# A change to a kernel

A Trainium2 kernel in raw Bass. Each change is traced through the code before it is run; then its result is given, and at the end why.

## The inputs

From the reference program:

~~~python
kernel_name = 'mk_flamingo_gated_d2_seqx_r4_58bd3a'
~~~

The reference program's inputs, by name, type and shape:

~~~text
x: float32 [8, 100, 512]
ctx_2048: float32 [8, 361, 512]
g_xattn: float32 [2]
g_ffn: float32 [2]
L0_xattn_wq: float32 [512, 2048]
L0_xattn_wk: float32 [512, 512]
L0_xattn_wv: float32 [512, 512]
L0_xattn_wo: float32 [2048, 512]
L0_xattn_wk_ctx: float32 [512, 512]
L0_xattn_wv_ctx: float32 [512, 512]
L0_xattn_q_norm_w: float32 [128]
L0_xattn_k_norm_w: float32 [128]
L0_ffn_w_fc: float32 [1280, 512]
L0_ffn_w_proj: float32 [512, 1280]
L1_xattn_Wq: float32 [512, 512]
L1_xattn_bq: float32 [512]
L1_xattn_Wkv: float32 [512, 1024]
L1_xattn_bkv: float32 [1024]
L1_xattn_Wp: float32 [512, 512]
L1_xattn_bp: float32 [512]
L1_ffn_gate_w: float32 [16, 512]
L1_ffn_w1: float32 [16, 512, 352]
L1_ffn_w2: float32 [16, 352, 512]
L1_ffn_sw1: float32 [1, 512, 352]
L1_ffn_sw2: float32 [1, 352, 512]
~~~

## The kernel

This version passes the check below. Parts that the changes do not touch are left out, as marked.

~~~python
from contextlib import ExitStack
import concourse.bass as bass
from concourse import mybir
F32 = mybir.dt.float32
F32R = mybir.dt.float32r
BF16 = mybir.dt.bfloat16
ALU = mybir.AluOpType
ACT = mybir.ActivationFunctionType
AX = mybir.AxisListType.X
NB, T, D = 8, 100, 512
SC = 361
KC = D // 128
# ... lines 13 to 15 left out
HQ, HKV, HD = 16, 4, 128
# ... lines 17 to 28 left out
NE, EH = 16, 352
# ... lines 30 to 36 left out
def layer0_attention(nc, env, x, ctxT, wq, wk, wv, wo, wkc, wvc, qw, kw, cos, sin, gates):
    X, ident, gate = env["X"], env["ident"], env["gate"]
    with ExitStack() as ctx:
        def sb(name, shape, dt=F32):
            return ctx.enter_context(nc.sbuf_tensor("a_" + name, shape, dt))
        def ps(name, shape, dt=F32):
            return ctx.enter_context(nc.psum_tensor("a_" + name, shape, dt))
        def sem(name):
            return ctx.enter_context(nc.semaphore("a_" + name))
        wq_sb = sb("wq", [128, KC, HQ * HD])
        wk_sb, wv_sb = sb("wk", [128, KC, HKV * HD]), sb("wv", [128, KC, HKV * HD])
        wkc_hl, wvc_hl = sb("wkc", [128, 2, KC, HKV * HD], F32R), sb("wvc", [128, 2, KC, HKV * HD], F32R)
# ... lines 49 to 54 stand in the diff
        cos_sb, sin_sb = sb("cos", [T, HD]), sb("sin", [T, HD])
        qw_sb, kw_sb = sb("qw", [T, HD]), sb("kw", [128, HD])
# ... lines 57 to 76 left out
        wkc_raw = v_sb[:]
# ... lines 78 to 80 left out
        pT = [ps(f"pT{i}", [128, 512]) for i in range(2)]
        pR = [ps(f"pR{i}", [128, 512]) for i in range(2)]
# ... lines 83 to 89 stand in the diff
        var_ready, std_ready, xn_ready = sem("var_ready"), sem("std_ready"), sem("xn_ready")
        piece_full = sem("piece_full")
# ... lines 92 to 105 left out
        SLOT = {0: XT, 1: 1, 3: 2, 5: 3, 7: 4, 9: 5, 11: 6, 13: 7, 15: 8}
        START = (("q", 0), ("q", 1), ("v", VS), ("q", 2), ("v", V0), ("q", 3), ("v", V0 + 1), ("v", V0 + 2))
# ... lines 108 to 119 stand in the diff
                sp.wait_ge(turn_full, TURNS * b - TURNS + 8)
                sp.dma_start(ctx_raw, ctxT[b]).then_inc(ctx_in, 16)
        @block.gpsimd
        def _(pool):
            make_identity(pool, nc, ident, const_ready)
            nc.gpsimd.memset(mask[:], 0.0)
            nc.gpsimd.memset(identb[:], 0.0)
            pool.drain()
            nc.gpsimd.affine_select(out=mask[:], in_=mask[:], compare_op=ALU.is_ge, fill=NEG, base=0,
                                    pattern=[[-1, T]], channel_multiplier=1)
            nc.gpsimd.affine_select(out=identb[:], in_=identb[:], compare_op=ALU.not_equal, fill=1.0, base=0,
                                    pattern=[[-1, T]], channel_multiplier=1).then_inc(mask_ready, 1)
        @block.tensor
        def _(pe):
            def piece(u, j, first=False):
# ... lines 135 to 141 left out
                if j == XT:
                    pe.wait_ge(xn_ready, u + 1)
                    for c in range(KC):
                        mm = nc.tensor.transpose(out[:, c * T:(c + 1) * T], xn[:, c * 128:(c + 1) * 128],
                                                 ident[0:T, 0:T])
# ... lines 147 to 162 left out
                if j < KS:
                    pe.wait_ge(wq_in, 16)
                    rhs = [wq_sb[:, c, (j - 1) * 512:j * 512] for c in range(KC)]
                else:
                    w_sb, w_in = (wk_sb, wk_in) if j == KS else (wv_sb, wv_in)
# ... lines 168 to 172 left out
            def turns_and_values(b):
                pe.wait_ge(piece_dve, DVEP * b + KS)
                for what, g in START:
# ... lines 176 to 179 left out
                    for r in range(REP):
                        h = REP * g + r
                        mm = nc.tensor.transpose(pT[g % 2][:, r * T:(r + 1) * T], qr[:, h * HD:(h + 1) * HD],
                                                 ident[0:T, 0:T])
                    mm.then_inc(turn_full, 1)
                pe.wait_ge(k_scaled, b + 1)
                for g in range(HKV):
                    pe.wait_ge(turn_free, TURNS * b + 4 + g + 1)
                    for c in range(4):
                        n = ROWS0[c]
                        mm = nc.tensor.transpose(pT[g % 2][:, OFF0[c]:OFF0[c] + n], kr[0:n, c, g * HD:(g + 1) * HD],
                                                 ident[0:n, 0:n])
# ... lines 192 to 201 left out
            def turn_probs(b, h):
                pe.wait_ge(p_ready, HQ * b + h + 1)
                pe.wait_ge(turn_free, TURNS * b + 8 + h + 1)
                for c in range(4):
                    n = ROWS0[c]
                    mm = nc.tensor.transpose(pT[h % 2][0:n, c * T:(c + 1) * T], P[:, h % 3, OFF0[c]:OFF0[c] + n],
                                             ident[0:T, 0:T])
# ... lines 209 to 240 left out
            pe.sem_inc(pv_full, 2)
# ... lines 242 to 248 left out
        @block.scalar
        def _(act):
# ... lines 251 to 257 left out
            def context_hi(u):
                act.wait_ge(ctx_in, 16 * (u + 1))
# ... lines 260 to 263 left out
            def batch(b, more):
                for what, g in START:
                    if what == "v":
                        if g == VS:
                            act.wait_ge(piece_dve, DVEP * b + DVEP)
                            nc.scalar.activation(qsr[:], qss[:], ACT.Sqrt, bias=eps_rms[0:T, :])
                            nc.scalar.activation(ksr[:], kss[:], ACT.Sqrt, bias=eps_rms[:, :]).then_inc(sqrt_done, 1)
# ... lines 271 to 281 left out
                for i in range(HQ + 2):
                    if i < HQ:
                        act.wait_ge(nm_ready, HQ * b + i + 1)
                        nc.scalar.activation(P[:, i % 3, :], pS[i % 2][0:T, 0:KEYS0], ACT.Exp, bias=nm[:, i:i + 1],
# ... lines 286 to 290 left out
                    if i >= 2:
# ... lines 292 to 294 left out
                            act.wait_ge(pv_full, HKV * b + h // REP + 1)
                        nc.scalar.copy(PTs[:, h // REP % 2, :, h % REP * T:(h % REP + 1) * T],
# ... lines 297 to 312 stand in the diff
        @block.vector
        def _(dve):
            def normalise(b):
                nc.vector.tensor_scalar(xn[:], X[0:T, b, :], mv[:, b, 0:1], rstd[:, b, :], ALU.subtract, ALU.mult)\
# ... lines 317 to 324 left out
            def rotate(dst, j, c_ap, s_ap):
# ... lines 326 to 334 left out
                nc.vector.tensor_tensor(dst, t1[:], t2[:], ALU.add).then_inc(piece_dve, 1)
# ... lines 336 to 358 left out
            def batch(b, more):
                dve.wait_ge(sqrt_done, b + 1)
                nc.vector.reciprocal(kscale[:], ksr[:])
                nc.vector.reciprocal(qscale[:], qsr[:])
# ... lines 363 to 375 left out
                for i in range(HQ + 5):
# ... lines 377 to 382 left out
                    if 1 <= i <= HQ:
                        h = i - 1
                        dve.wait_ge(exp_done, 2 + HQ * b + h + 1)
                        nc.vector.reciprocal(rden[:, h:h + 1], den[:, h:h + 1])
# ... lines 387 to 400 left out
                                                  pV[:, 0:REP * T].rearrange("p (r t) -> p r t", r=REP))\
                                .then_inc(av_done, 1)
# ... lines 403 to 408 stand in the diff
            nc.vector.memset(eps_rms[:], HD * EPS_RMS)
# ... lines 410 to 432 stand in the diff
                if j == KS:
                    context_lo(0)
# ... lines 435 to 441 stand in the diff
            batch(NB - 1, False)
def layer0_ffn(nc, env, w_fcT, w_projT):
    X, ident, gate = env["X"], env["ident"], env["gate"]
    N = HALF * T
    with ExitStack() as ctx:
        def sb(name, shape, dt=F32):
            return ctx.enter_context(nc.sbuf_tensor("b_" + name, shape, dt))
        def ps(name, shape, dt=F32):
            return ctx.enter_context(nc.psum_tensor("b_" + name, shape, dt))
        def sem(name):
            return ctx.enter_context(nc.semaphore("b_" + name))
        wf, wp = sb("wf", [128, KC * FH]), sb("wp", [128, FC * D])
        below = sb("below", [128, KC * FH], BF16)
        qf, qp = sb("qf", [128, KC, FH], F32R), sb("qp", [128, FC, D], F32R)
# ... lines 456 to 462 stand in the diff
        relu, hid = sb("relu", [128, 2, N]), sb("hid", [128, 2, N])
        hp = sb("hp", [128, 2, FC, N], F32R)
# ... lines 465 to 471 left out
        var_ready, std_ready, xn_ready, x_full = sem("var_ready"), sem("std_ready"), sem("xn_ready"), sem("x_full")
# ... lines 473 to 475 left out
        o_full, o_done = sem("o_full"), sem("o_done")
        FPARTS, PPARTS = 2, 5
        block = ctx.enter_context(nc.Block())
        @block.sync
        def _(sp):
            for i, (dst, src) in enumerate(((wf, w_fcT), (wp, w_projT))):
                sp.dma_start(dst[:].rearrange("p (c n) -> p c n", n=src.shape[1]),
                             src.rearrange("(c p) n -> p c n", p=128)).then_inc(w_in[i], 16)
        @block.tensor
        def _(pe):
            for b in range(NB):
                pe.wait_ge(xn_ready, b + 1)
                if b >= 2:
                    pe.wait_ge(xlo_ready, b - 1)
                for c in range(KC):
                    mm = nc.tensor.transpose(pX[b % 2][:, c * T:(c + 1) * T], xn[:, b % 2, c * 128:(c + 1) * 128],
                                             ident[0:T, 0:T])
                mm.then_inc(x_full, 1)
            pe.wait_ge(ones_ready, 1)
            def total(i):
                pe.wait_ge(abs_done, i + 1)
                nc.tensor.matmul(pM[i][:, 0:1], ones[:], rowsum[:, i:i + 1], start=True, stop=True).then_inc(sum_full, 1)
            total(0)
            pe.wait_ge(xlo_ready, NB)
            for f in range(2):
                for m in range(FC):
                    at = FC * f + m
                    pe.wait_ge(q_ready, FPARTS if m >= FC // FPARTS else 1)
                    if at >= 2:
                        pe.wait_ge(relu_ready, at - 1)
                    for k, (p, c) in enumerate((p, c) for p in range(2) for c in range(KC)):
                        mm = nc.tensor.matmul(pH[m % 2][:, 0:N], qf[:, c, m * 128:(m + 1) * 128],
                                              xp[:, p, c, f * N:(f + 1) * N], start=(k == 0), stop=(k == 2 * KC - 1))
                    mm.then_inc(h_full, 1)
                    if at == 1:
                        total(1)
                pe.wait_ge(q_ready, FPARTS + PPARTS)
                pe.wait_ge(lo_ready, FC * (f + 1))
                for j in range(HALF):
                    if HALF * f + j >= 2:
                        pe.wait_ge(o_done, HALF * f + j - 1)
                    for k, (m, p) in enumerate((m, p) for m in range(FC) for p in range(2)):
                        mm = nc.tensor.matmul(pO[j % 2][0:T, :], hp[:, p, m, j * T:(j + 1) * T], qp[:, m, :],
                                              start=(k == 0), stop=(k == 2 * FC - 1))
                    mm.then_inc(o_full, 1)
        @block.scalar
        def _(act):
            act.wait_ge(var_ready, 1)
            nc.scalar.activation(std[:], mv[:, :, 1:2], ACT.Sqrt, bias=eps[:]).then_inc(std_ready, 1)
            for b in range(NB):
                act.wait_ge(x_full, b + 1)
                nc.scalar.copy(xp[:, 0, :, b * T:(b + 1) * T], pX[b % 2][:, 0:KC * T].rearrange("p (c t) -> p c t", c=KC))\
                    .then_inc(xhi_ready, 1)
            for i, w in enumerate((wf, wp)):
                act.wait_ge(w_in[i], 16)
                if i:
                    act.drain()
                nc.scalar.activation(absw[:], w[:], ACT.Abs, accum_out=rowsum[:, i:i + 1]).then_inc(abs_done, 1)
            for f in range(2):
                for m in range(FC + 1):
                    at = FC * f + m
                    if m < FC:
                        act.wait_ge(h_full, at + 1)
                        nc.scalar.activation(relu[:, m % 2, :], pH[m % 2][:, 0:N], ACT.Relu).then_inc(relu_ready, 1)
                    if m >= 1:
                        if at >= 3:
                            act.wait_ge(lo_ready, at - 2)
                        nc.scalar.activation(hid[:, (m - 1) % 2, :], relu[:, (m - 1) % 2, :], ACT.Square)
                        nc.scalar.activation(hp[:, 0, m - 1, :], relu[:, (m - 1) % 2, :], ACT.Square).then_inc(hi_ready, 1)
                    act.drain()
        @block.vector
# ... lines 547 to 557 stand in the diff
            dve.drain()
            def normalise(b):
                if b >= 2:
                    dve.wait_ge(x_full, b - 1)
                nc.vector.tensor_scalar(xn[:, b % 2, :], X[0:T, b, :], mv[:, b, 0:1], rstd[:, b, :],
# ... lines 563 to 590 left out
            for f in range(2):
# ... lines 592 to 604 left out
                if f == 0:
# ... lines 606 to 609 left out
                    nc.vector.tensor_tensor(scale[:], scale[:], gate[:, 2:3], ALU.mult)
                    dve.drain()
                for j in range(HALF):
                    dve.wait_ge(o_full, HALF * f + j + 1)
                    nc.vector.scalar_tensor_tensor(X[0:T, HALF * f + j, :], pO[j % 2][0:T, :], scale[0:T, :],
                                                   X[0:T, HALF * f + j, :], ALU.mult, ALU.add).then_inc(o_done, 1)
def fake_quant_steps(nc, dve, absmax, step, inv, group_scale=1.0):
    nc.vector.tensor_scalar(step, absmax, group_scale / 127.0, 1e-8, ALU.mult, ALU.max)
    dve.drain()
    nc.vector.reciprocal(inv, step)
# ... lines 620 to 623 left out
def layer1_context(nc, env, ctxT, Wkv, bkv):
    X, mv, rstd = env["X"], env["mv"], env["rstd"]
    K3T, V, vstep = env["K3T"], env["V"], env["vstep"]
    NCH = NB * NC
    with ExitStack() as ctx:
        def sb(name, shape, dt=F32):
            return ctx.enter_context(nc.sbuf_tensor("c_" + name, shape, dt))
        def ps(name, shape, dt=F32):
            return ctx.enter_context(nc.psum_tensor("c_" + name, shape, dt))
        def sem(name):
            return ctx.enter_context(nc.semaphore("c_" + name))
        scratch = env["scratch"]
# ... lines 636 to 639 left out
        bias = sb("bias", [128, 2 * D])
# ... lines 641 to 645 left out
        stats, std, eps = sb("stats", [T, 6]), sb("std", [T, NB, 1]), sb("eps", [T, 1])
        identb = env["identb"]
# ... lines 648 to 651 left out
        ctx_in = [sem("ctx_in0"), sem("ctx_in1")]
# ... lines 653 to 660 left out
        var_ready, std_ready = sem("var_ready"), sem("std_ready")
        block = ctx.enter_context(nc.Block())
# ... lines 663 to 673 left out
        @block.sync
        def _(sp):
            sp.dma_start(ctx_sb[0], ctxT[0]).then_inc(ctx_in[0], 16)
            sp.dma_start(wkv, Wkv.rearrange("(c p) n -> p c n", p=128)).then_inc(w_in, 16)
            sp.dma_start(ctx_sb[1], ctxT[1]).then_inc(ctx_in[1], 16)
            sp.dma_start(bias[:], bkv.partition_broadcast(128)).then_inc(bias_in, 16)
            with sp.Fori(1, NB // 2) as w:
                for i in range(2):
                    sp.wait_ge(kv_full, BODY * w - BODY + NC * (i + 1))
                    sp.dma_start(ctx_sb[i], ctxT[2 * w + i]).then_inc(ctx_in[i], 16)
        @block.gpsimd
        def _(pool):
            nc.gpsimd.memset(identb[:], 0.0)
            pool.drain()
            nc.gpsimd.affine_select(out=identb[:], in_=identb[:], compare_op=ALU.not_equal, fill=1.0, base=0,
                                    pattern=[[-1, 128]], channel_multiplier=1).then_inc(ident_ready, 1)
            pool.wait_ge(vmax_ready, 1)
            nc.gpsimd.partition_all_reduce(vall[:], vmax[:], 128, bass.bass_isa.ReduceOp.max).then_inc(vall_ready, 1)
        @block.tensor
        def _(pe):
            def turn(w, k):
                n = CROWS[k % NC]
                pe.wait_ge(lo_ready, 1 + BODY * w + k + 1)
                pe.wait_ge(copied, 2 * (BODY * w + k) + 2)
                for j in range(2):
                    out = pT[k % 2][j][:].bitcast(BF16)
                    for r in range(8):
                        mm = nc.tensor.transpose(out[0:96, r * 128:r * 128 + n], k3[0:n, k % 2, 8 * j + r, :],
                                                 identb[0:n, 0:n])
                mm.then_inc(turned, 1)
            pe.sem_inc(turned, 2)
            pe.wait_ge(w_in, 16)
            pe.wait_ge(ident_ready, 1)
            def step(w, k):
                if k < BODY:
                    i, c = k // NC, k % NC
                    n = CROWS[c]
                    if c == 0:
                        pe.wait_ge(ctx_in[i], 16 * (w + 1))
                    pe.wait_ge(kv_read, BODY * w + k + 1)
                    for half, out in ((0, pK[k % 2]), (1, pV[k % 2])):
                        for d in range(KC):
                            mm = nc.tensor.matmul(out[0:n, :], ctx_sb[i][:, d, COFF[c]:COFF[c] + n],
                                                  wkv[:, d, half * D:(half + 1) * D], start=(d == 0), stop=(d == KC - 1))
                    mm.then_inc(kv_full, 1)
                if exists(w, k - 2):
                    turn(w, k - 2)
            chunks(pe, step, 2)
        @block.scalar
        def _(act):
            act.sem_inc(copied, 4)
            act.wait_ge(var_ready, 1)
            nc.scalar.activation(std[:], mv[:, :, 1:2], ACT.Sqrt, bias=eps[:]).then_inc(std_ready, 1)
            def step(w, k):
                if exists(w, k - 2):
                    q = k - 2
                    n = CROWS[q % NC]
                    act.wait_ge(turned, 2 + BODY * w + q + 1)
                    at = 2 * SC * w + SC * (q // NC) + COFF[q % NC]
                    for j in range(2):
                        nc.scalar.copy(K3T[:, 8 * j:8 * j + 8, bass.ds(at, n)],
                                       pT[q % 2][j][:].bitcast(BF16).rearrange("p (r t) -> p r t", t=128)[0:96, :, 0:n])\
                            .then_inc(copied, 1)
                if k < BODY:
                    n = CROWS[k % NC]
                    act.wait_ge(kq_ready, BODY * w + k + 1)
                    act.wait_ge(turned, BODY * w + k + 1)
                    nc.scalar.copy(k3[0:n, k % 2, :, 0:D1], kq[0:n, :].rearrange("p (h d) -> p h d", d=D1))\
                        .then_inc(hi_ready, 1)
                    act.wait_ge(kv_read, 2 + BODY * w + k + 1)
                    act.wait_ge(lo_ready, BODY * w + k + 1)
                    nc.scalar.activation(absv[0:n, :], Vf[0:n, 2 * NC * w + k, :], ACT.Abs).then_inc(abs_ready, 1)
                    act.wait_ge(rest_ready, BODY * w + k + 1)
                    nc.scalar.copy(k3[0:n, k % 2, :, D1:2 * D1], rest[0:n, :].rearrange("p (h d) -> p h d", d=D1))\
                        .then_inc(mid_ready, 1)
            chunks(act, step, 2)
        @block.vector
        def _(dve):
            dve.sem_inc(kv_read, 2)
            dve.sem_inc(lo_ready, 1)
            nc.vector.memset(eps[:], EPS_LN)
# ... lines 755 to 757 left out
            for b in range(NB):
                nc.vector.bn_stats(stats[:], X[0:T, b, :])
                dve.drain()
                nc.vector.bn_aggr(mv[:, b, :], stats[:])
                dve.drain()
            dve.sem_inc(var_ready, 1)
            dve.wait_ge(std_ready, 1)
            nc.vector.reciprocal(rstd[:], std[:])
            def step(w, k):
                q = k - 1
                m = CROWS[q % NC]
                if k < BODY:
                    n = CROWS[k % NC]
                    dve.wait_ge(kv_full, BODY * w + k + 1)
                    nc.vector.tensor_tensor(kb[0:n, :], pK[k % 2][0:n, :], bias[0:n, 0:D], ALU.add)
# ... lines 773 to 776 left out
                if k < BODY:
# ... lines 778 to 786 left out
                    nc.vector.tensor_tensor(Vf[0:n, 2 * NC * w + k, :], pV[k % 2][0:n, :], bias[0:n, D:2 * D], ALU.add)\
# ... lines 788 to 799 left out
            dve.sem_inc(vmax_ready, 1)
# ... lines 801 to 804 left out
            with dve.Fori(0, NB) as b:
                at = NC * b
                v = Vf[:, bass.ds(at, 2), :]
                w = Vf[0:last, bass.ds(at + 2, 1), :]
# ... lines 809 to 811 left out
                nc.vector.tensor_scalar(V[:, bass.ds(at, 2), :], v, MAGIC, -MAGIC, ALU.add, ALU.add)
                nc.vector.tensor_scalar(V[0:last, bass.ds(at + 2, 1), :], w, MAGIC, -MAGIC, ALU.add, ALU.add)
                dve.drain()
def layer1_attention(nc, env, Wq, bq, Wp, bp):
    X, gate, ident, identb, mv, rstd = (env[k] for k in ("X", "gate", "ident", "identb", "mv", "rstd"))
    K3T, V, vstep = env["K3T"], env["V"], env["vstep"]
# ... lines 818 to 825 left out
    with ExitStack() as ctx:
        def sb(name, shape, dt=F32):
            return ctx.enter_context(nc.sbuf_tensor("d_" + name, shape, dt))
        def ps(name, shape, dt=F32):
            return ctx.enter_context(nc.psum_tensor("d_" + name, shape, dt))
        def sem(name):
            return ctx.enter_context(nc.semaphore("d_" + name))
        wq, wp = sb("wq", [128, KC, D]), sb("wp", [128, KC, D])
# ... lines 834 to 837 left out
        qnew, qstep, nqstep = sb("qnew", [T, H1]), sb("qstep", [T, H1]), sb("nqstep", [T, H1])
        q3 = sb("q3", [T, H1, 3, D1], BF16)
# ... lines 840 to 846 stand in the diff
        IT = sb("IT", [128, 2, NCH, T], BF16)
        O, On, OT, y = sb("O", [T, D]), sb("On", [T, D]), sb("OT", [128, KC, T]), sb("y", [T, D])
# ... lines 849 to 859 left out
        o_done, O_ready = sem("o_done"), sem("O_ready")
        OT_ready = sem("OT_s")
        block = ctx.enter_context(nc.Block())
# ... lines 863 to 891 left out
        @block.sync
        def _(sp):
            sp.dma_start(wq[:], Wq.rearrange("(c p) n -> p c n", p=128)).then_inc(w_in, 16)
            sp.dma_start(bq_sb[:], bq.partition_broadcast(T)).then_inc(bias_in, 16)
            sp.dma_start(bp_sb[:], bp.partition_broadcast(T)).then_inc(bias_in, 16)
            sp.dma_start(wp[:], Wp.rearrange("(c p) n -> p c n", p=128)).then_inc(w_in, 16)
        @block.tensor
        def _(pe):
# ... lines 900 to 903 left out
            def turn_x(at, base, t):
                bank = take(at, base, "x")
                pe.wait_ge(xn_ready, t + 1)
                for c in range(KC):
                    mm = nc.tensor.transpose(pT[bank][:, c * T:(c + 1) * T], xn[:, c * 128:(c + 1) * 128], ident[0:T, 0:T])
                mm.then_inc(t_full[bank], 1)
            def project(at, base, name, part, lhs, w):
                a, b = COLS[part]
# ... lines 912 to 915 left out
            def project_q(at, base, t, part):
                if part == 0:
                    pe.wait_ge(xnT_ready, t + 1)
                project(at, base, f"q{part}", part, xnT, wq)
# ... lines 920 to 928 left out
            def turn_O(at, base, t, name="o"):
                pe.wait_ge(O_ready, t + 1)
                bank = take(at, base, name)
                for c in range(KC):
                    mm = nc.tensor.transpose(pT[bank][:, c * T:(c + 1) * T], On[:, c * 128:(c + 1) * 128], ident[0:T, 0:T])
                mm.then_inc(t_full[bank], 1)
            def project_O(at, base, t, part, name="y"):
                if part == 0:
                    pe.wait_ge(OT_ready, t + 1)
                project(at, base, f"{name}{part}", part, OT, wp)
# ... lines 939 to 997 left out
            for part in range(3):
                project_q(at, 0, 0, part)
# ... lines 1000 to 1008 left out
        @block.scalar
        def _(act):
            def copy_x(at, base, t):
# ... lines 1012 to 1014 left out
                act.sem_inc(xnT_ready, 1)
            def copy_q(at, base, t, j):
# ... lines 1017 to 1021 left out
                act.sem_inc(q_ready, 1)
            def copy_O(at, base, name="o"):
# ... lines 1024 to 1026 left out
                act.sem_inc(OT_ready, 1)
            def exps(t, h, between=None):
                act.wait_ge(nm_ready, H1 * t + h + 1)
                act.wait_ge(rounded, H1 * t + h + 1)
                for s, (key, keys) in enumerate(PIECE):
                    nc.scalar.activation(E[:, h % 2, key:key + keys], pS[s][0:T, 0:keys], ACT.Exp,
                                         bias=nm[:, h % 2, 0:1], scale=nm[:, h % 2, 1:2],
# ... lines 1034 to 1046 left out
            def tile(t, first, more):
# ... lines 1048 to 1063 left out
                act.sem_inc(o_done, 1)
                if not more:
                    copy_O(at, base, "last_o")
            for s in range(PARTS):
                act.sem_inc(e_done[s], 1)
            for i in range(2):
                act.sem_inc(t_free[i], 1)
# ... lines 1071 to 1080 left out
        @block.vector
        def _(dve):
            heads = lambda t_: t_[:].rearrange("p (h d) -> p h d", d=D1)
            def normalise(t):
                nc.vector.tensor_scalar(xn[:], X[0:T, t, :], mv[:, t, 0:1], rstd[:, t, :], ALU.subtract, ALU.mult)\
                    .then_inc(xn_ready, 1)
            def take_q(at, base, part):
                a, b = COLS[part]
                bank = full(dve, at, base, f"q{part}")
# ... lines 1090 to 1104 left out
            def maxima(t, h):
                first = PARTS * (h % 2)
                for s, (_, keys) in enumerate(PIECE):
# ... lines 1108 to 1110 left out
                nc.vector.tensor_reduce(top[:], mx[:, first:first + PARTS], AX, ALU.max)
                nc.vector.tensor_copy(nm[:, h % 2, 1:2], qstep[:, h:h + 1])
                dve.drain()
                nc.vector.tensor_scalar(nm[:, h % 2, 0:1], top[:], nqstep[:, h:h + 1], LN255, ALU.mult, ALU.add)\
                    .then_inc(nm_ready, 1)
            def rounds(t, h):
                dve.wait_ge(e_done[PARTS - 1], 1 + H1 * t + h + 1)
                nc.vector.tensor_scalar(I[:, h % 2, 0:KEYS1], E[:, h % 2, :], MAGIC, -MAGIC, ALU.add, ALU.add)\
                    .then_inc(rounded, 1)
            def finish(t):
                nc.vector.tensor_reduce(rden[:], dsum[:], AX, ALU.add)
                dve.drain()
                nc.vector.reciprocal(rden[:], rden[:])
                dve.wait_ge(o_done, t + 1)
# ... lines 1125 to 1128 left out
            def add_O(at, base, t, part, name="y"):
                a, b = COLS[part]
                bank = full(dve, at, base, f"{name}{part}")
# ... lines 1132 to 1137 stand in the diff
                    if i == H1:
                        nc.vector.tensor_copy(dsum[:, 0:H1 - 1, :], den[:, 0:H1 - 1, :])
# ... lines 1140 to 1162 left out
                if not more:
                    dve.drain()
                    finish(t)
                    for part in range(3):
                        add_O(at, base, t, part, "last_y")
                dve.drain()
            dve.sem_inc(rounded, 2)
# ... lines 1170 to 1175 left out
            for part in range(3):
                take_q(at, 0, part)
# ... lines 1178 to 1182 left out
            rounds(0, 0)
            tile(0, True, True)
# ... lines 1185 to 1191 stand in the diff
    with ExitStack() as ctx:
        def sb(name, shape, dt=F32):
            return ctx.enter_context(nc.sbuf_tensor("e_" + name, shape, dt))
        def ps(name, shape, dt=F32):
            return ctx.enter_context(nc.psum_tensor("e_" + name, shape, dt))
        def sem(name):
            return ctx.enter_context(nc.semaphore("e_" + name))
        NW = 2
        w1_sb = [sb(f"w1{i}", [128, KC, EH]) for i in range(NW)]
        w2_sb = [sb(f"w2{i}", [128, len(EROWS), D]) for i in range(NW)]
        gw = sb("gw", [128, KC, NE])
        xn = sb("xn", [T, 2, D])
        w1_hl = [sb(f"w1_hl{i}", [128, 2, KC, EH], F32R) for i in range(NW)]
        w2_hl = [sb(f"w2_hl{i}", [128, 2, len(EROWS), D], F32R) for i in range(NW)]
        xT = sb("xT", [128, KC, NB * T])
# ... lines 1207 to 1213 stand in the diff
        gscore = sb("gscore", [T, NB, GR])
        grank, gcmp = sb("grank", [T, NB, GR]), sb("gcmp", [T, NB, GR])
        rank, cmp = sb("rank", [T, NB, NE]), sb("cmp", [T, NB, NE])
        total = sb("total", [T, NB, 1])
        weight = sb("weight", [T, NB, NE + 1])
# ... lines 1219 to 1223 left out
        var_ready, std_ready = sem("var_ready"), sem("std_ready")
# ... lines 1225 to 1230 left out
        w1_hi, w2_hi = sem("w1_hi"), sem("w2_hi")
        w1_split, w2_split = sem("w1_split"), sem("w2_split")
# ... lines 1233 to 1238 stand in the diff
        def number(e, i):
            return e if isinstance(e, int) else NW * e + i
        @block.sync
        def _(sp):
            def load(e, i):
                sp.dma_start(w1_sb[i][:], w1[e]).then_inc(w_in[i], 16)
                sp.dma_start(w2_sb[i][:, 0:2, :], w2[e, 0:256, :].rearrange("(c p) n -> p c n", p=128)).then_inc(w_in[i], 16)
                sp.dma_start(w2_sb[i][0:EROWS[2], 2, :], w2[e, 256:EH, :]).then_inc(w_in[i], 16)
            sp.dma_start(gw[:], gate_wT.rearrange("(c p) n -> p c n", p=128)).then_inc(gw_in, 16)
            for i in range(NW):
                load(i, i)
            with sp.Fori(1, NE // NW) as w:
                for i in range(NW):
                    sp.wait_ge(w_used[i], w)
# ... lines 1253 to 1258 stand in the diff
            for b in range(NB):
                pe.wait_ge(xn_ready, b + 1)
                if b >= 2:
                    pe.wait_ge(xT_ready, b - 1)
                for c in range(KC):
                    mm = nc.tensor.transpose(pX[b % 2][:, c * T:(c + 1) * T], xn[:, b % 2, c * 128:(c + 1) * 128],
                                             ident[0:T, 0:T])
# ... lines 1266 to 1268 left out
            for b in range(NB):
                for c in range(KC):
                    mm = nc.tensor.matmul(pX[0][0:T, b * NE:(b + 1) * NE], xT[:, c, b * T:(b + 1) * T], gw[:, c, :],
# ... lines 1272 to 1284 left out
            def output_half(e, i, half):
# ... lines 1286 to 1288 left out
                for j in range(HALF):
                    k = HALF * half + j
                    pe.wait_ge(o_done, OPER * number(e, i) + k + 1)
# ... lines 1292 to 1302 left out
            with pe.Fori(0, NE // NW) as w:
                for i in range(NW):
                    expert(w, i)
            expert(NE, 0)
        @block.scalar
        def _(act):
            act.sem_inc(h_ready, 3)
            act.wait_ge(var_ready, 1)
            nc.scalar.activation(std[:], mv[:, :, 1:2], ACT.Sqrt, bias=eps[:]).then_inc(std_ready, 1)
# ... lines 1312 to 1323 left out
            nc.scalar.activation(score[:], pX[0][0:T, 0:NB * NE].rearrange("p (b e) -> p b e", e=NE), ACT.Sigmoid)\
                .then_inc(score_ready, 1)
            def expert(e, i, after=None):
                at = number(e, i)
                for half in range(2):
                    for m in range(NM):
                        act.wait_ge(h_full, HPER * at + NM * half + m + 1)
                        act.wait_ge(h_split, HPER * at + NM * half + m + 1)
                        if m == 0:
                            act.wait_ge(o_full, OPER * at + HALF * half + HALF)
# ... lines 1334 to 1339 left out
            with act.Fori(0, NE // NW) as w:
                for i in range(NW):
                    expert(w, i, (w + i, 1 - i))
            expert(NE, 0)
        @block.vector
        def _(dve):
# ... lines 1346 to 1356 stand in the diff
            dve.drain()
            for b in range(NB):
                if b >= 2:
                    dve.wait_ge(x_full, b - 1)
                nc.vector.tensor_scalar(xn[:, b % 2, :], X[0:T, b, :], mv[:, b, 0:1], rstd[:, b, :],
# ... lines 1362 to 1370 left out
            def split_w2(at, i):
# ... lines 1372 to 1377 left out
                dve.sem_inc(w_used[i], 1)
# ... lines 1379 to 1401 left out
            rank_of(rank, cmp, score, NE)
# ... lines 1403 to 1406 left out
            op(nc.vector.reciprocal(total[:], total[:]))
            op(nc.vector.memset(weight[:], 1.0))
            op(nc.vector.tensor_tensor(weight[:, :, 0:NE], score[:], total[:].to_broadcast([T, NB, NE]), ALU.mult))
            op(nc.vector.tensor_scalar(weight[:], weight[:], gate[0:T, 3:4], None, ALU.mult))
            dve.sem_inc(o_done, 4)
            dve.sem_inc(h_split, 6)
            def expert(e, i, more=True):
# ... lines 1414 to 1422 left out
                for k in range(NB):
                    if more and k == HALF:
                        split_w2(at + 1, 1 - i)
                    dve.wait_ge(o_full, OPER + OPER * at + k + 1)
                    nc.vector.scalar_tensor_tensor(X[0:T, k, :], pO[k % 4][0:T, :], weight[:, k, bass.ds(at, 1)],
                                                   X[0:T, k, :], ALU.mult, ALU.add).then_inc(o_done, 1)
                dve.drain()
            with dve.Fori(0, NE // NW) as w:
# ... lines 1431 to 1442 stand in the diff
        layer0_ffn(nc, env, dram["w_fcT"], dram["w_projT"])
        with ExitStack() as inner:
            def sb(name, shape, dt=F32):
                env[name] = inner.enter_context(nc.sbuf_tensor(name, shape, dt))
            sb("mv", [T, NB, 2])
            sb("rstd", [T, NB, 1])
            sb("identb", [128, 128], BF16)
            sb("vstep", [128, D])
            sb("K3T", [96, H1, KEYS1], BF16)
            sb("scratch", [128, KC * (1024 + 2 * SC)])
# ... lines 1453 to 1469 stand in the diff
    f = np.outer(np.arange(T, dtype=np.float32), inv).astype(np.float32)
    cos, sin = np.cos(f).astype(np.float32), np.sin(f).astype(np.float32)
    return np.concatenate([cos, cos], 1), np.concatenate([-sin, sin], 1)
def kernel(**inputs):
# ... lines 1474 to 1479 left out
    data = {
# ... lines 1481 to 1484 left out
        "wq": a["L0_xattn_wq"], "wk": a["L0_xattn_wk"], "wv": a["L0_xattn_wv"], "wo": a["L0_xattn_wo"],
# ... lines 1486 to 1490 left out
        "gate_wT": a["L1_ffn_gate_w"].T,
        "w1": _np.concatenate([a["L1_ffn_w1"], a["L1_ffn_sw1"]]).reshape(NE + 1, KC, 128, EH).transpose(0, 2, 1, 3),
        "w2": _np.concatenate([a["L1_ffn_w2"], a["L1_ffn_sw2"]]),
# ... lines 1494 to 1496 left out
    arrays, dram = {}, {}
    for name, v in data.items():
        v = _np.ascontiguousarray(v)
        arrays["in_" + name] = v
        dram[name] = nc.dram_tensor("in_" + name, v.shape, _mybir.dt.from_np(v.dtype), kind="ExternalInput").ap()
    out = nc.dram_tensor("out_0", (NB, T, D), F32, kind="ExternalOutput").ap()
    build(nc, dram, out)
    r = _run(nc, [arrays], core_ids=[0])
    return r.results[0]["out_0"]
~~~

## The check

Each version is built for the chip and then run in the instruction-level simulator with its race detector on. The run must end, and the outputs must be finite and agree with the reference within bounds. A version can fail by a data race, a semaphore race, a deadlock, NaN or inf, wrong values, a read of memory that it has not written, or a refusal by the build. The simulator fills memory that was never written with NaN and refuses most reads of bytes that still belong to an earlier tile. The race detector takes semaphore waits and drains, with what follows from them, as order. Queue order serves between TensorE's matmuls and transposes, except in the row-tile case below; on another engine it does not order a compute instruction's write after an earlier compute instruction's read, whatever the distance. It also counts as data races, when nothing orders them, two engines on one PSUM bank and 32-partition quadrant, reads included; two matmuls from different row tiles of one tiling mode into one bank and quadrant; and two Pool instructions in which different Q7 cores both read or both write the same 16 partitions, the cores being counted from each operand's start partition. A wait on an engine's compute instruction covers its earlier compute instructions. Most reads of SBUF or PSUM bytes last written under another tensor's name are refused, padding included.

## Change 1, to the kernel above

~~~diff
--- before.py
+++ after.py
@@ -49,6 +49,7 @@
         wo_sb = sb("wo", [128, HQ, D])
         ctx_hl = sb("ctx", [128, 2, KC, SC], F32R)
         xn, xnT = sb("xn", [T, D]), sb("xnT", [128, KC, T])
+        mv_one = sb("mv_one", [T, 1, 2])
         stats, mv = sb("stats", [T, 6]), sb("mv", [T, NB, 2])
         std, rstd = sb("std", [T, NB, 1]), sb("rstd", [T, NB, 1])
         eps_ln, eps_rms = sb("eps_ln", [128, 1]), sb("eps_rms", [128, 1])
@@ -83,7 +84,7 @@
         pV, pY = ps("pV", [128, 512]), ps("pY", [128, 512])
         x_in, wkc_in, wq_in, wk_in, wv_in, wvc_in, wo_in, small_in = (
             sem(n) for n in ("x_in", "wkc_in", "wq_in", "wk_in", "wv_in", "wvc_in", "wo_in", "small_in"))
-        ctx_in = sem("ctx_in")
+        ctx_in, rest_in = sem("ctx_in"), sem("rest_in")
         const_ready, mask_ready = sem("const_ready"), sem("mask_ready")
         ctx_hi, ctx_split = sem("ctx_hi"), sem("ctx_split")
         w_hi, w_split = sem("w_hi"), sem("w_split")
@@ -108,12 +109,14 @@
         block = ctx.enter_context(nc.Block())
         @block.sync
         def _(sp):
-            sp.dma_start(X[0:T], x.rearrange("b p d -> p b d")).then_inc(x_in, 16)
+            sp.dma_start(X[0:T, 0, :], x[0]).then_inc(x_in, 16)
             sp.dma_start(ctx_raw, ctxT[0]).then_inc(ctx_in, 16)
             for dst, src in ((cos_sb, cos), (sin_sb, sin), (qw_sb, qw.partition_broadcast(T)),
                              (kw_sb, kw.partition_broadcast(128)), (g_sb, gates.partition_broadcast(128))):
                 sp.dma_start(dst[:], src).then_inc(small_in, 16)
-            for dst, src, done in ((wq_sb[:], wq, wq_in), (wk_sb[:], wk, wk_in), (wkc_raw, wkc, wkc_in),
+            sp.dma_start(wq_sb[:], wq.rearrange("(c p) n -> p c n", p=128)).then_inc(wq_in, 16)
+            sp.dma_start(X[0:T, 1:NB, :], x[1:NB].rearrange("b p d -> p b d")).then_inc(rest_in, 16)
+            for dst, src, done in ((wk_sb[:], wk, wk_in), (wkc_raw, wkc, wkc_in),
                                    (wv_sb[:], wv, wv_in), (wvc_raw, wvc, wvc_in), (wo_sb[:], wo, wo_in)):
                 sp.dma_start(dst, src.rearrange("(c p) n -> p c n", p=128)).then_inc(done, 16)
             with sp.Fori(1, NB) as b:
@@ -297,16 +300,18 @@
                                        pT[h % 2][:, 0:4 * T].rearrange("p (c t) -> p c t", c=4)).then_inc(turn_free, 1)
             act.sem_inc(turn_free, 2)
             act.sem_inc(exp_done, 2)
+            act.wait_ge(var_ready, 1)
+            nc.scalar.activation(std[:, 0:1], mv[:, 0:1, 1:2], ACT.Sqrt, bias=eps_ln[0:T, :]).then_inc(std_ready, 1)
             act.wait_ge(gate_ready, 1)
             nc.scalar.activation(gate[:], g_sb[:], ACT.Tanh)
-            act.wait_ge(var_ready, 1)
-            nc.scalar.activation(std[:], mv[:, :, 1:2], ACT.Sqrt, bias=eps_ln[0:T, :]).then_inc(std_ready, 1)
             context_hi(0)
             for j in range(Q0, VS):
                 if j == K0:
                     weights_hi(wkc_hl, wkc_raw, wkc_in)
                 squares(0, j, first=True)
             weights_hi(wvc_hl, wvc_raw, wvc_in)
+            act.wait_ge(var_ready, 2)
+            nc.scalar.activation(std[:, 1:NB], mv[:, 1:NB, 1:2], ACT.Sqrt, bias=eps_ln[0:T, :]).then_inc(std_ready, 1)
             with act.Fori(0, NB - 1) as b:
                 batch(b, True)
             batch(NB - 1, False)
@@ -403,6 +408,13 @@
                 dve.wait_ge(y_full, b + 1)
                 nc.vector.scalar_tensor_tensor(X[0:T, b, :], pY[0:T, :], gate[0:T, 0:1], X[0:T, b, :],
                                                ALU.mult, ALU.add).then_inc(y_done, 1)
+                dve.drain()
+                nc.vector.bn_stats(stats[:], X[0:T, b, :])
+                dve.drain()
+                nc.vector.bn_aggr(mv_one[:, 0, :], stats[:])
+                dve.drain()
+                nc.vector.tensor_copy(env["mv_next"][:, bass.ds(b, 1), :], mv_one[:])
+                dve.drain()
             dve.sem_inc(av_done, 1)
             dve.sem_inc(y_done, 1)
             nc.vector.memset(eps_ln[:], EPS_LN)
@@ -410,23 +422,24 @@
             nc.vector.memset(kss[:], 1.0)
             nc.vector.memset(pT[0][:], 0.0)
             nc.vector.memset(pT[1][:], 0.0)
+            dve.drain()
+            def statistics(b):
+                nc.vector.bn_stats(stats[:], X[0:T, b, :])
+                dve.drain()
+                nc.vector.bn_aggr(mv[:, b, :], stats[:])
+                dve.drain()
+            dve.wait_ge(x_in, 16)
+            statistics(0)
+            dve.sem_inc(var_ready, 1)
             dve.wait_ge(small_in, 80)
-            dve.drain()
             dve.sem_inc(gate_ready, 1)
             hf = HD // 2
             for w, c_ap, s_ap in ((qw_sb, qcos, qsin), (kw_sb, kcos, ksin)):
                 nc.vector.tensor_tensor(c_ap[:], cos_sb[:], w[0:T, :], ALU.mult)
                 nc.vector.tensor_tensor(s_ap[:, 0:hf], sin_sb[:, 0:hf], w[0:T, hf:HD], ALU.mult)
                 nc.vector.tensor_tensor(s_ap[:, hf:HD], sin_sb[:, hf:HD], w[0:T, 0:hf], ALU.mult)
-            dve.wait_ge(x_in, 16)
-            for b in range(NB):
-                nc.vector.bn_stats(stats[:], X[0:T, b, :])
-                dve.drain()
-                nc.vector.bn_aggr(mv[:, b, :], stats[:])
-                dve.drain()
-            dve.sem_inc(var_ready, 1)
             dve.wait_ge(std_ready, 1)
-            nc.vector.reciprocal(rstd[:], std[:])
+            nc.vector.reciprocal(rstd[:, 0:1], std[:, 0:1])
             dve.drain()
             normalise(0)
             for j in range(VS):
@@ -435,7 +448,14 @@
                 if j == K0:
                     weights_lo(wkc_hl, wkc_raw, 1)
                 piece(0, j)
+                if 1 <= j < NB:
+                    if j == 1:
+                        dve.wait_ge(rest_in, 16)
+                    statistics(j)
+            dve.sem_inc(var_ready, 1)
             weights_lo(wvc_hl, wvc_raw, 2)
+            dve.wait_ge(std_ready, 2)
+            nc.vector.reciprocal(rstd[:, 1:NB], std[:, 1:NB])
             dve.drain()
             with dve.Fori(0, NB - 1) as b:
                 batch(b, True)
@@ -456,7 +476,7 @@
         absw = sb("absw", [128, KC * FH])
         rowsum, ones = sb("rowsum", [128, 2]), sb("ones", [128, 128])
         mean, thr, nthr, scale = sb("mean", [128, 2]), sb("thr", [128, 2]), sb("nthr", [128, 2]), sb("scale", [128, 1])
-        stats, mv, eps = sb("stats", [T, 6]), sb("mv", [T, NB, 2]), sb("eps", [T, 1])
+        mv, eps = env["mv_next"], sb("eps", [T, 1])
         std, rstd = sb("std", [T, NB, 1]), sb("rstd", [T, NB, 1])
         xn = sb("xn", [T, 2, D])
         xp = sb("xp", [128, 2, KC, NB * T], F32R)
@@ -547,11 +567,7 @@
         def _(dve):
             nc.vector.memset(ones[:], 1.0).then_inc(ones_ready, 1)
             nc.vector.memset(eps[:], EPS_LN)
-            for b in range(NB):
-                nc.vector.bn_stats(stats[:], X[0:T, b, :])
-                dve.drain()
-                nc.vector.bn_aggr(mv[:, b, :], stats[:])
-                dve.drain()
+            dve.drain()
             dve.sem_inc(var_ready, 1)
             dve.wait_ge(std_ready, 1)
             nc.vector.reciprocal(rstd[:], std[:])
@@ -840,7 +856,8 @@
         Q3T = sb("Q3T", [96, H1, T], BF16)
         mx, nm, den, rden = sb("mx", [T, 2 * PARTS]), sb("nm", [T, 2, 2]), sb("den", [T, H1, PARTS]), sb("rden", [T, H1, 1])
         dsum = sb("dsum", [T, H1, PARTS])
-        top = sb("top", [T, 1])
+        mv_one = sb("mv_one", [T, 1, 2])
+        top, stats = sb("top", [T, 1]), sb("stats", [T, 6])
         E = sb("E", [T, 2, KEYS1])
         PAD = 128 - CROWS[-1]
         I = sb("I", [T, 2, KEYS1 + PAD], BF16)
@@ -1132,6 +1149,14 @@
                 nc.vector.tensor_tensor(y[:, a:b], pT[bank][0:T, 0:b - a], bp_sb[:, a:b], ALU.add).then_inc(t_free[bank], 1)
                 dve.drain()
                 nc.vector.scalar_tensor_tensor(X[0:T, t, a:b], y[:, a:b], gate[0:T, 1:2], X[0:T, t, a:b], ALU.mult, ALU.add)
+                if part == 2:
+                    dve.drain()
+                    nc.vector.bn_stats(stats[:], X[0:T, t, :])
+                    dve.drain()
+                    nc.vector.bn_aggr(mv_one[:, 0, :], stats[:])
+                    dve.drain()
+                    nc.vector.tensor_copy(env["mv_next"][:, bass.ds(t, 1), :], mv_one[:])
+                    dve.drain()
             def tile(t, first, more):
                 at, base = uses(t, first, more)
                 for i in range(LAG, H1 + LAG):
@@ -1185,7 +1210,7 @@
             with dve.Fori(1, NB - 1) as t:
                 tile(t, False, True)
             tile(NB - 1, False, False)
-def layer1_moe(nc, env, gate_wT, w1, w2):
+def layer1_moe(nc, env, gate_wT, w1, w2, out):
     X, gate, ident = env["X"], env["gate"], env["ident"]
     N = HALF * T
     GR, GS = 4, 4
@@ -1207,7 +1232,7 @@
         xT_hl = sb("xT_hl", [128, 2, KC, NB * T], F32R)
         hT = sb("hT", [128, 2, len(EROWS), N])
         hT_hl = sb("hT_hl", [128, 2, 2, len(EROWS), N], F32R)
-        stats, mv, eps = sb("stats", [T, 6]), sb("mv", [T, NB, 2]), sb("eps", [T, 1])
+        mv, eps = env["mv_next"], sb("eps", [T, 1])
         std, rstd = sb("std", [T, NB, 1]), sb("rstd", [T, NB, 1])
         score = sb("score", [T, NB, NE])
         pair = sb("pair", [T, NB * GR, 6])
@@ -1233,6 +1258,7 @@
         o_full = sem("o_full")
         o_done = sem("o_done")
         w_used = [sem(f"w_used{i}") for i in range(NW)]
+        stored = sem("stored")
         block = ctx.enter_context(nc.Block())
         NM = len(EROWS)
         HPER, OPER = 2 * NM, NB
@@ -1253,6 +1279,10 @@
                     load(NW * w + i, i)
             sp.wait_ge(w_used[0], NE // NW)
             load(NE, 0)
+            for k in range(NB):
+                sp.wait_ge(o_done, 4 + OPER * NE + k + 1)
+                sp.dma_start(out[k], X[0:T, k, :]).then_inc(stored, 16)
+            sp.wait_ge(stored, 16 * NB)
         @block.tensor
         def _(pe):
             pe.sem_inc(o_full, OPER)
@@ -1346,11 +1376,7 @@
             def op(ins):
                 dve.drain()
             nc.vector.memset(eps[:], EPS_LN)
-            for b in range(NB):
-                nc.vector.bn_stats(stats[:], X[0:T, b, :])
-                dve.drain()
-                nc.vector.bn_aggr(mv[:, b, :], stats[:])
-                dve.drain()
+            dve.drain()
             dve.sem_inc(var_ready, 1)
             dve.wait_ge(std_ready, 1)
             nc.vector.reciprocal(rstd[:], std[:])
@@ -1431,12 +1457,13 @@
                 for i in range(NW):
                     expert(w, i)
             expert(NE, 0, more=False)
-def build(nc, dram, out, stop="E"):
+def build(nc, dram, out):
     with ExitStack() as ctx:
         X = ctx.enter_context(nc.sbuf_tensor("X", [128, NB, D], F32))
         ident = ctx.enter_context(nc.sbuf_tensor("ident", [128, 128], F32))
         gate = ctx.enter_context(nc.sbuf_tensor("gate", [128, 4], F32))
-        env = {"X": X, "ident": ident, "gate": gate}
+        mv_next = ctx.enter_context(nc.sbuf_tensor("mv_next", [T, NB, 2], F32))
+        env = {"X": X, "ident": ident, "gate": gate, "mv_next": mv_next}
         layer0_attention(nc, env, dram["x"], dram["ctxT"], dram["wq"], dram["wk"], dram["wv"], dram["wo"],
                          dram["wk_ctx"], dram["wv_ctx"], dram["q_norm_w"], dram["k_norm_w"], dram["cos"], dram["sin"],
                          dram["gates"])
@@ -1453,17 +1480,7 @@
             env["V"] = env["scratch"][:, 0:NB * NC * D // 2].bitcast(BF16).rearrange("p (c n) -> p c n", n=D)
             layer1_context(nc, env, dram["ctxT"], dram["Wkv"], dram["bkv"])
             layer1_attention(nc, env, dram["Wq"], dram["bq"], dram["Wp"], dram["bp"])
-        layer1_moe(nc, env, dram["gate_wT"], dram["w1"], dram["w2"])
-        store_out(nc, env, out)
-def store_out(nc, env, out):
-    X = env["X"]
-    with ExitStack() as ctx:
-        stored = ctx.enter_context(nc.semaphore("stored"))
-        block = ctx.enter_context(nc.Block())
-        @block.sync
-        def _(sp):
-            sp.dma_start(out.rearrange("b p d -> p b d"), X[0:T]).then_inc(stored, 16)
-            sp.wait_ge(stored, 16)
+        layer1_moe(nc, env, dram["gate_wT"], dram["w1"], dram["w2"], out)
 def rope_tables():
     import numpy as np
     inv = (1.0 / np.float32(10000.0) ** (np.arange(0, HD, 2, dtype=np.float32) / np.float32(HD))).astype(np.float32)
~~~

### Trace

1. The diff in order.
 - Layer 0 buffers: adds `mv_one` [T,1,2] and the semaphore `rest_in`.
 - Layer 0 sync: `X` arrives as row 0 (`x_in`) and rows 1..7 (`rest_in`, queued behind wq). wq leaves the tuple loop.
 - Layer 0 scalar: `std[:, 0:1]` after `var_ready` 1, before the Tanh; `std[:, 1:NB]` after `var_ready` 2, before the batch loop.
 - Layer 0 vector, finish: `stats`, `mv_one`, then `mv_next[:, ds(b,1), :]` after the residual add.
 - Layer 0 vector, prologue: `statistics(b)`, called for 0 first and for 1..7 inside the piece loop; split `rstd`.
 - ffn and MoE: `mv` becomes `env["mv_next"]`; own `stats` and loops removed, one drain added.
 - Layer 1 attention: adds `mv_one` and `stats`; statistics when `part == 2`.
 - MoE: takes `out`, has a new semaphore `stored`, stores row by row behind `o_done`.
 - build: allocates `mv_next` [T,NB,2]; `store_out` removed.

2. Input DMAs. `X[0:T, 0, :]` and `x[0]` are both [100,512]. `X[0:T, 1:NB, :]` is [100,7,512] and matches `x[1:NB].rearrange("b p d -> p b d")`. The wq rearrange is the one that the loop applied. Does anything read rows 1..7 before `rest_in`? The first such read is `statistics(1)`, directly after `dve.wait_ge(rest_in, 16)` at j == 1. Each of the two loads has its own semaphore, so the Trainium skill's warning about two DMAs sharing one semaphore does not apply to them. Every printed read of X in layer 0 is on the vector engine, behind these waits.

3. Does the piece loop reach j = 7? It runs `for j in range(VS)`. The definition of VS is left out. `SLOT` lists pieces 1 to 8 besides XT; `piece` uses `(j - 1) * 512` for j below KS, with HQ*HD = 2048 giving four Q pieces 1..4, then KS. Three K context pieces (361 rows in chunks of at most 128) follow, and `START` places VS, V0, V0+1, V0+2 apart from those. That gives Q 1..4, KS 5, K0 6, 7, 8, VS 9, agreeing with slots 1..8. So j takes 0..8, and `1 <= j < NB` fires for 1..7. All eight rows of mv are written.

4. `var_ready` and `std_ready`. Vector: memsets including `eps_ln`, drain, wait `x_in`, `statistics(0)` ending in a drain, then `var_ready` = 1. Scalar waits 1, writes `std[:, 0:1]` [T,1,1] from `mv[:, 0:1, 1:2]` [T,1,1], `std_ready` = 1. Vector waits 1, takes `rstd[:, 0:1]`, drains, `normalise(0)`. After the pieces, with `statistics(7)` drained, `var_ready` = 2; scalar waits 2 and writes the remaining seven; vector waits `std_ready` 2, writes `rstd[:, 1:NB]`, drains, then enters the loop. Each semaphore has one incrementing engine and its increments come in sequence, so no wait can be met by a foreign increment.

5. Could the second round deadlock? Scalar's wait for `var_ready` 2 follows `squares(0, j)` for Q0..VS-1 and `weights_hi(wvc_hl, ...)`. Vector's increment needs pieces 0..8 only; what those need from scalar (squares, context_hi and weights_hi of wkc among it) comes earlier in scalar's stream. `weights_lo(wvc_hl, ...)`, between vector's increment and its wait, needs `weights_hi(wvc_hl, ...)`, which stands before scalar's wait. The bodies are left out, but the printed order has no cycle. On the first round, `var_ready` 1 needs only `x_in`, and `gate_ready` comes after `small_in`, which needs DMAs alone.

6. Did a removed drain matter? The drain before `sem_inc(gate_ready)` moved above `statistics(0)`. Scalar's Tanh reads `g_sb`, a DMA target covered by `dve.wait_ge(small_in, 80)`, which still precedes the increment. The qcos/qsin products lost the drains of the statistics loop; the `dve.drain()` after the first reciprocal stands before `normalise(0)` and every piece. Closed there.

7. `stats` in layer 0. `statistics` and the finish code share it. bn_stats writes, drain, bn_aggr reads, drain: both the read after write and the next overwrite are separated. The Trainium skill says that the vector engine's own flush does not make a same-engine read after write safe, so these drains are needed, and all are present.

8. Finish in layer 0. The residual add writes `X[0:T, b, :]`, then drain, bn_stats, drain, bn_aggr into `mv_one[:, 0, :]`, drain, tensor_copy [T,1,2] into `mv_next[:, bass.ds(b, 1), :]`, drain. The last drain protects `mv_one` on the next trip. `b` may be a loop register; `X[0:T, b, :]` is already indexed with it in the printed add, and a dynamic `ds` slice as an output appears in `V[:, bass.ds(at, 2), :]`. For the Python integer of the last batch, `weight[:, k, bass.ds(at, 1)]` with number(NE, 0) = 16 shows the integer form. Each row gets its residual add once, so mv_next has rows 0..7, holding statistics of X after the attention add, which is what the ffn computed.

9. ffn. Scalar reads `mv_next` after `var_ready`, though the vector writes lie in the previous Block. Is that ordered? Those writes precede vector's `sem_inc(var_ready, 1)` in the same stream, with drains after them, and scalar waits for that increment. `eps` is covered by the new drain. The vector reads of mv in `normalise` come after drains.

10. Layer 1 attention. `add_O` updates `X[0:T, t, a:b]` per part; at part 2 a drain precedes bn_stats over all 512 columns. The printed `for part in range(3)` for the last tile runs 0, 1, 2. The order inside a steady tile is in left-out lines; a use-ordered list of names `y0..y2` is implied, not shown. The old mv_next values are overwritten here; the last readers were in ffn, and scalar's ffn read is covered by vector's wait on `std_ready`. Later `normalise(t)` uses `env["mv"]`, a different tensor.

11. MoE start. Vector drains, increments `var_ready`; scalar reads mv_next after it. Nothing between attention and MoE writes X, so the statistics are current.

12. Output stores. `dve.sem_inc(o_done, 4)`, then 8 increments per expert. After experts 0..15 the count is 4 + 128 = 132. The shared expert makes 133 for k = 0, 136 for k = 3, 140 for k = 7. Sync waits 4 + 8*16 + k + 1: 133, 136, 140. Each wait needs exactly the final add into row k. The store reads row k while vector writes rows above k: disjoint. `sem_inc` 4 and the attached increments are all vector's, in order. No later write to X exists, since `more=False` ends the kernel. Sync reaches these waits after `load(NE, 0)`, which the experts need first, so no cycle. `stored` is waited on once, at 128 = 8*16, the full total, so sharing it among eight DMAs is harmless. Shapes are [100,512] on both sides.

13. Space and names. The long-lived growth is 64 bytes for mv_next, plus 8 in layer 0 attention and 8 and 24 in layer 1 attention; ffn and MoE lose their own. Attention's total cannot be formed, lines of allocations being left out. Tensor names `a_mv_one`, `d_mv_one`, `d_stats` and `mv_next` are new, and every first read follows a write under that name. No PSUM access is added.

14. Weighing. No fault was found. The riskiest new access is the store of `X[0:T, k, :]`, closed by `sp.wait_ge(o_done, 4 + OPER * NE + k + 1)`; next is the row coverage of `statistics(j)`, closed by the piece numbering. Left open are the part order in unseen tile lines and the attention space. The forecast is that the version passes.

Verdict before the run: it passes the check (chance of passing: 88 in 100).

### Result

The version passed the check.

## Why change 1 passed

A near version failed with a semaphore race:

~~~text
SemaphoreRace: SP (I-60) increments semaphore 100:a_x_in from 16 to 32 and is not ordered after DVE (I-1457)'s wait for it >= 16, which can be met by SP (I-52) (incremented it to 16) and also by this update: on hardware the wait may pass after either.
~~~

From that version to this one (the hunks that bear on the fault; 4 others are left out):

~~~diff
--- before.py
+++ after.py
@@ -84,5 +85,5 @@
         x_in, wkc_in, wq_in, wk_in, wv_in, wvc_in, wo_in, small_in = (
             sem(n) for n in ("x_in", "wkc_in", "wq_in", "wk_in", "wv_in", "wvc_in", "wo_in", "small_in"))
-        ctx_in = sem("ctx_in")
+        ctx_in, rest_in = sem("ctx_in"), sem("rest_in")
         const_ready, mask_ready = sem("const_ready"), sem("mask_ready")
         ctx_hi, ctx_split = sem("ctx_hi"), sem("ctx_split")
@@ -115,5 +116,5 @@
                 sp.dma_start(dst[:], src).then_inc(small_in, 16)
             sp.dma_start(wq_sb[:], wq.rearrange("(c p) n -> p c n", p=128)).then_inc(wq_in, 16)
-            sp.dma_start(X[0:T, 1:NB, :], x[1:NB].rearrange("b p d -> p b d")).then_inc(x_in, 16)
+            sp.dma_start(X[0:T, 1:NB, :], x[1:NB].rearrange("b p d -> p b d")).then_inc(rest_in, 16)
             for dst, src, done in ((wk_sb[:], wk, wk_in), (wkc_raw, wkc, wkc_in),
                                    (wv_sb[:], wv, wv_in), (wvc_raw, wvc, wvc_in), (wo_sb[:], wo, wo_in)):
@@ -448,5 +451,5 @@
                 if 1 <= j < NB:
                     if j == 1:
-                        dve.wait_ge(x_in, 32)
+                        dve.wait_ge(rest_in, 16)
                     statistics(j)
             dve.sem_inc(var_ready, 1)
~~~

The place most easily broken is the split load of `X`. Row 0 arrives on `x_in`, rows 1 to 7 on a second DMA from the same engine. Here that DMA increments `rest_in`, and the vector engine runs `dve.wait_ge(rest_in, 16)` before `statistics(1)`, the first read of those rows. So `dve.wait_ge(x_in, 16)` can be met by one DMA only.

In the near version the later DMA ended in `.then_inc(x_in, 16)` and the second wait was `dve.wait_ge(x_in, 32)`. The message reports exactly that: SP (I-60) takes `a_x_in` from 16 to 32 and is not ordered after DVE (I-1457)'s wait for 16, which SP (I-52) was to meet. Sync issues the second load without waiting for vector or for the first load to complete, so the increment is ordered neither after the wait nor after the increments that the wait counted. The deciding rule comes from the message, and the Trainium skill's DMA page supports it: completions from two DMAs in flight can together fill a count before the first has landed.

The other four hunks between these two versions are left out above; the message names only `a_x_in`. At the end, `4 + OPER * NE + k + 1` gives 133 to 140, each met only by the last add into row k, so the stores are ordered too.

The trace in hindsight. The forecast was right. Step 2 decided it: two loads, two semaphores, and the `rest_in` wait before the first read of rows 1 to 7. Steps 4 and 12 recount correctly: `var_ready` 1 and 2, `o_done` 133 to 140, `stored` 128. Step 12 shares `stored` among eight DMAs safely, because its only wait is for the full total.

Step 5 says that vector's second increment needs pieces 0 to 8 only; it also stands behind `dve.wait_ge(rest_in, 16)`, which a load that sync issues without waiting meets, so there is still no cycle.

Step 3 inferred VS = 9 from `SLOT` and `START`, its definition being left out. Step 5 rested on the unprinted bodies of `squares`, `weights_hi` and `weights_lo`; step 10 on the unseen order of parts in `tile`; step 13 on an attention total that could not be formed. The pass settles these for the build and the simulator; it is no proof of how the chip behaves.

To carry over. When one load is split into two DMAs in flight and the first part is waited on alone, check that each part has its own semaphore: an intermediate wait on a shared one can be met by the other DMA's increments.
